# A change to a kernel

A Trainium2 kernel in Tile for eight cores. Each change is traced through the code before it is run; then its result is given, and at the end why.

## The inputs

From the reference program:

~~~python
kernel_name = 'mk_conv_seq_d2_conv_nchw128_bf2295'
~~~

The reference program's inputs, by name, type and shape, before any split over the cores:

~~~text
x: bfloat16 [4, 128, 64, 64]
L0_conv_Wq: bfloat16 [128, 128]
L0_conv_bq: bfloat16 [128]
L0_conv_Wk: bfloat16 [128, 128]
L0_conv_bk: bfloat16 [128]
L0_conv_Wv: bfloat16 [128, 128]
L0_conv_bv: bfloat16 [128]
L0_conv_Wo: bfloat16 [128, 128]
L0_conv_bo: bfloat16 [128]
L0_conv_gamma: bfloat16 [128]
L0_conv_beta: bfloat16 [128]
L1_conv_conv_spatial_w: bfloat16 [128, 128, 3, 3]
L1_conv_conv_spatial_b: bfloat16 [128]
L1_conv_conv_spectral_w: bfloat16 [256, 256, 1, 1]
L1_conv_conv_spectral_b: bfloat16 [256]
L1_conv_in_proj_w: bfloat16 [512, 128]
L1_conv_conv1d_w: bfloat16 [256, 1, 4]
L1_conv_conv1d_b: bfloat16 [256]
L1_conv_x_proj_w: bfloat16 [40, 256]
L1_conv_dt_proj_w: bfloat16 [256, 8]
L1_conv_dt_proj_b: bfloat16 [256]
L1_conv_A_log: bfloat16 [256, 16]
L1_conv_D: bfloat16 [256]
L1_conv_out_proj_w: bfloat16 [128, 256]
~~~

## The kernel

This version passes the check below.

~~~python
import numpy as np
import ml_dtypes
import concourse.bass as bass
import concourse.tile as tile
from concourse import mybir
F32 = mybir.dt.float32
BF16 = mybir.dt.bfloat16
AF = mybir.ActivationFunctionType
OP = mybir.AluOpType
GROUPS = [list(range(8))]
NTOK = 4096
T = 512
NCH = NTOK // T
HT = T // 2
NH = 4
NKB = NTOK // 128
SCALE = 32 ** -0.5
def input_shard_spec():
    return {"x": (("core_a", "core_b"), None, None, None)}
def _constants():
    hk = np.zeros(64)
    for w in range(1, 64, 2):
        hk[w] = 1.0 / np.tan(np.pi * w / 64) / 32
    i = np.arange(64)
    hm = hk[(i[None, :] - i[:, None]) % 64]
    hr = hk[(i[None, :] + i[:, None]) % 64]
    rr = ((i[None, :] + i[:, None]) % 64 == 0).astype(np.float64)
    z = np.zeros((64, 64))
    same = np.block([[hm, z], [z, hm]])
    mir_h = np.block([[z, hr], [hr, z]])
    mir_r = np.block([[z, rr], [rr, z]])
    ident = np.eye(128)
    ones0 = np.zeros((128, 128))
    ones0[0] = 1.0
    delta = np.zeros((128, 128))
    delta[0, 0] = 1.0
    delta[1, :64] = -hk
    cst = np.stack([ident, same, mir_h, mir_r, ones0, delta], axis=1)
    return cst.astype(ml_dtypes.bfloat16)
def kernel(tc, ins, outs):
    nc = tc.nc
    out = outs[0]
    pid = nc.partition_id()
    half = pid % 2
    pair = pid // 2
    nc.scalar.preload_act_table_set("natural_log_exp_and_others")
    cst_dram = nc.inline_tensor(_constants(), name="csts")
    ones512_dram = nc.inline_tensor(
        np.concatenate([np.ones((1, 512)), np.zeros((127, 512))]).astype(ml_dtypes.bfloat16), name="ones512")
    from contextlib import ExitStack
    with ExitStack() as es:
        cpool = es.enter_context(tc.sbuf_pool(name="consts", bufs=1))
        dpool = es.enter_context(tc.tile_pool(name="dram", bufs=2, space=bass.MemoryType.DRAM))
        wpool = es.enter_context(tc.sbuf_pool(name="work", bufs=2))
        spool_cm = tc.sbuf_pool(name="setup", bufs=1)
        spool = spool_cm.__enter__()
        ps_s = es.enter_context(tc.psum_pool(name="ps_s", bufs=2))
        ps_pv = es.enter_context(tc.psum_pool(name="ps_pv", bufs=1))
        ps_y = es.enter_context(tc.psum_pool(name="ps_y", bufs=1))
        ps_o = es.enter_context(tc.psum_pool(name="ps_o", bufs=2))
        def const(shape, dt, name):
            return cpool.tile(shape, dt, name=name, tag=name)
        def psum(name, dt=F32, n=512):
            return ps_o.tile([128, n], dt, name=name, tag="o")
        x_flat = ins["x"][0].rearrange("c h w -> c (h w)")
        xb = spool.tile([128, NTOK], BF16, name="xb", tag="xb", bufs=1)
        for i in range(4):
            nc.sync.dma_start(out=xb[:, i * 1024:(i + 1) * 1024], in_=x_flat[:, i * 1024:(i + 1) * 1024])
        xq = const([128, NCH, HT], BF16, "xq")
        nc.scalar.dma_start(
            out=xq[:],
            in_=x_flat.rearrange("c (k j t) -> c k j t", k=NCH, j=2)[:, :, bass.ds(half, 1), :].rearrange("c k j t -> c k (j t)"))
        wqkvo = const([128, 4, 128], BF16, "wqkvo")
        for i, nm in enumerate("qkvo"):
            nc.scalar.dma_start(out=wqkvo[:, i, :], in_=ins[f"L0_conv_W{nm}"][:, :])
        csts = const([128, 6, 128], BF16, "cst_sb")
        nc.sync.dma_start(out=csts[:], in_=cst_dram[:])
        ident, m_same, m_mirh, m_mirr, ones0, delta = (csts[:, i, :] for i in range(6))
        ones512 = const([128, 512], BF16, "ones512_sb")
        nc.sync.dma_start(out=ones512[:], in_=ones512_dram[:])
        vecs = const([128, 16], BF16, "vecs")
        vecf = const([128, 16], F32, "vecf")
        nc.gpsimd.memset(vecs[:], 0.0)
        col = lambda ap: ap.rearrange("(p o) -> p o", o=1)
        VQ, VK, VV, VG, VB, VSB, VBR, VBI, VDT, VD, VCO, VCX = range(12)
        for i, nm in ((VQ, "L0_conv_bq"), (VK, "L0_conv_bk"), (VV, "L0_conv_bv"), (VG, "L0_conv_gamma"), (VB, "L0_conv_beta"), (VSB, "L1_conv_conv_spatial_b")):
            nc.sync.dma_start(out=vecs[:, i:i + 1], in_=col(ins[nm][:]))
        dyn = lambda ap, h: ap[bass.ds(h * 128, 128)]
        other = 1 - half
        nc.sync.dma_start(out=vecs[:, VDT:VDT + 1], in_=col(dyn(ins["L1_conv_dt_proj_b"], half)))
        nc.sync.dma_start(out=vecs[:, VD:VD + 1], in_=col(dyn(ins["L1_conv_D"], half)))
        nc.vector.tensor_copy(vecf[:], vecs[:])
        kt = const([128, NTOK], BF16, "kt")
        v = const([128, NKB, NH, 33], BF16, "v")
        qt = spool.tile([128, NCH, HT], BF16, name="qt", tag="qt", bufs=1)
        qm = [const([128, NH, HT], BF16, f"qm{k}") for k in range(NCH)]
        nc.gpsimd.memset(v[:, :, :, 32:33], 1.0)
        for k in range(NCH):
            nc.gpsimd.memset(qm[k][:], 0.0)
        for i in range(8):
            pk = psum("pk")
            nc.tensor.matmul(pk[:], lhsT=wqkvo[:, 1, :], rhs=xb[:, i * 512:(i + 1) * 512], start=True, stop=True)
            nc.vector.tensor_scalar(out=kt[:, i * 512:(i + 1) * 512], in0=pk[:], scalar1=vecf[:, VK:VK + 1], scalar2=None, op0=OP.add)
            if i % 2 == 0:
                c = i // 2
                pq = psum("pq")
                nc.tensor.matmul(pq[:], lhsT=wqkvo[:, 0, :], rhs=xq[:, 2 * c:2 * c + 2, :].rearrange("p k t -> p (k t)"), start=True, stop=True)
                nc.vector.tensor_scalar(out=qt[:, 2 * c:2 * c + 2, :].rearrange("p k t -> p (k t)"), in0=pq[:], scalar1=vecf[:, VQ:VQ + 1], scalar2=None, op0=OP.add)
                for k in (2 * c, 2 * c + 1):
                    for h in range(NH):
                        nc.vector.tensor_copy(qm[k][32 * h:32 * h + 32, h, :], qt[32 * h:32 * h + 32, k, :])
            pv_ = psum("pvp")
            for b in range(4):
                nc.tensor.matmul(pv_[:, b * 128:(b + 1) * 128], lhsT=xb[:, (4 * i + b) * 128:(4 * i + b + 1) * 128], rhs=wqkvo[:, 2, :], start=True, stop=True)
            nc.scalar.copy(out=v[:, 4 * i:4 * i + 4, :, 0:32], in_=pv_[:].rearrange("p (b h d) -> p b h d", b=4, h=NH))
        def tr(dst, srcs):
            pt = ps_o.tile([128, len(srcs), 128], BF16, name="ptr", tag="o")
            for i, s in enumerate(srcs):
                p_in, f_in = s.shape
                nc.tensor.transpose(pt[0:f_in, i, 0:p_in], s, ident[0:p_in, 0:p_in])
            nc.vector.tensor_copy(dst, pt[0:dst.shape[0], :, 0:dst.shape[2]])
        stg = lambda shape, dt, name: spool.tile(shape, dt, name=name, tag=name, bufs=1)
        cw = stg([128, 128 * 9], BF16, "cw")
        nc.sync.dma_start(out=cw[:], in_=ins["L1_conv_conv_spatial_w"].rearrange("o c a b -> o (c a b)"))
        sw = stg([128, 2, 2, 128], BF16, "sw")
        for i in range(2):
            nc.sync.dma_start(out=sw[:, i].rearrange("p a b -> p (a b)"),
                              in_=ins["L1_conv_conv_spectral_w"][i * 128:(i + 1) * 128].rearrange("o c a b -> o (c a b)"))
        ipw = stg([128, 3, 128], BF16, "ipw")
        nc.sync.dma_start(out=ipw[:, 0, :], in_=dyn(ins["L1_conv_in_proj_w"], half))
        nc.sync.dma_start(out=ipw[:, 1, :], in_=dyn(ins["L1_conv_in_proj_w"], other))
        nc.sync.dma_start(out=ipw[:, 2, :], in_=ins["L1_conv_in_proj_w"][bass.ds(half * 128 + 256, 128)])
        c1w = stg([128, 2, 4], BF16, "c1w")
        c1f = stg([128, 2, 4], F32, "c1f")
        cbr = stg([1, 2, 128], BF16, "cbr")
        xpw = stg([40, 2, 128], BF16, "xpw")
        opw = stg([128, 128], BF16, "opw")
        for i, h in enumerate((half, other)):
            nc.sync.dma_start(out=c1w[:, i, :], in_=dyn(ins["L1_conv_conv1d_w"], h).rearrange("d o k -> d (o k)"))
            nc.sync.dma_start(out=cbr[:, i, :], in_=dyn(ins["L1_conv_conv1d_b"], h).rearrange("(o d) -> o d", o=1))
            nc.sync.dma_start(out=xpw[:, i, :], in_=ins["L1_conv_x_proj_w"][:, bass.ds(h * 128, 128)])
        nc.sync.dma_start(out=opw[:], in_=ins["L1_conv_out_proj_w"][:, bass.ds(half * 128, 128)])
        dpw = stg([128, 8], BF16, "dpw")
        nc.sync.dma_start(out=dpw[:], in_=dyn(ins["L1_conv_dt_proj_w"], half))
        alog = stg([128, 16], BF16, "alog")
        nc.sync.dma_start(out=alog[:], in_=dyn(ins["L1_conv_A_log"], half))
        nc.vector.tensor_copy(c1f[:], c1w[:])
        aneg = const([128, 16], F32, "aneg")
        nc.scalar.activation(aneg[:], alog[:], AF.Exp)
        nc.vector.tensor_scalar(out=aneg[:], in0=aneg[:], scalar1=-1.0, scalar2=None, op0=OP.mult)
        comb = stg([128, 4, 128], BF16, "comb")
        w11, w12, w21, w22 = sw[:, 0, 0, :], sw[:, 0, 1, :], sw[:, 1, 0, :], sw[:, 1, 1, :]
        for i, (a, b, op) in enumerate(((w12, w21, OP.subtract), (w12, w21, OP.add), (w11, w22, OP.subtract), (w11, w22, OP.add))):
            nc.vector.tensor_tensor(comb[:, i, :], a, b, op)
        nc.vector.tensor_scalar(out=comb[:, 0, :], in0=comb[:, 0, :], scalar1=0.25, scalar2=None, op0=OP.mult)
        nc.vector.tensor_scalar(out=comb[:, 1, :], in0=comb[:, 1, :], scalar1=-0.25, scalar2=None, op0=OP.mult)
        nc.vector.tensor_scalar(out=comb[:, 2:4, :], in0=comb[:, 2:4, :], scalar1=0.25, scalar2=None, op0=OP.mult)
        cwt = stg([128, 9, 128], BF16, "cwt")
        nc.vector.tensor_scalar(out=cwt[:], in0=cw[:].rearrange("p (c t) -> p t c", t=9), scalar1=0.5, scalar2=None, op0=OP.mult)
        nc.vector.tensor_tensor(cwt[:, 4, :], cwt[:, 4, :], comb[:, 3, :], OP.add)
        convw = const([128, 9, 128], BF16, "convw")
        tr(convw[:, 0:4, :], [cwt[:, i, :] for i in range(4)])
        tr(convw[:, 4:8, :], [cwt[:, i, :] for i in range(4, 8)])
        tr(convw[:, 8:9, :], [cwt[:, 8, :]])
        zw = const([128, 3, 128], BF16, "zw")
        tr(zw[:], [comb[:, i, :] for i in range(3)])
        ipk = stg([128, 2, 4, 128], BF16, "ipk")
        for i in range(2):
            for k in range(4):
                nc.vector.tensor_scalar(out=ipk[:, i, k, :], in0=ipw[:, i, :], scalar1=c1f[:, i, k:k + 1], scalar2=None, op0=OP.mult)
        xcw = const([128, 2, 4, 128], BF16, "xcw")
        for i in range(2):
            tr(xcw[:, i], [ipk[:, i, k, :] for k in range(4)])
        zpw = const([128, 1, 128], BF16, "zpw")
        tr(zpw[:], [ipw[:, 2, :]])
        opt = const([128, 1, 128], BF16, "opt")
        tr(opt[:], [opw[:]])
        xpt = const([128, 2, 128], BF16, "xpt")
        nc.gpsimd.memset(xpt[:], 0.0)
        tr(xpt[:, :, 0:40], [xpw[:, 0, :], xpw[:, 1, :]])
        dpt = const([128, 1, 128], BF16, "dpt")
        nc.gpsimd.memset(dpt[:], 0.0)
        tr(dpt[0:8], [dpw[:]])
        cbrow = const([128, 2, 128], BF16, "cbrow")
        nc.gpsimd.memset(cbrow[:], 0.0)
        nc.vector.tensor_copy(cbrow[0:1], cbr[:])
        diagd = const([128, 128], BF16, "diagd")
        nc.vector.tensor_scalar(out=diagd[:], in0=ident, scalar1=vecf[:, VD:VD + 1], scalar2=None, op0=OP.mult)
        hsb = const([128, 1], F32, "hsb")
        nc.vector.tensor_scalar(out=hsb[:], in0=vecf[:, VSB:VSB + 1], scalar1=0.5, scalar2=None, op0=OP.mult)
        sbrow = const([128, 128], BF16, "sbrow")
        nc.gpsimd.memset(sbrow[:], 0.0)
        for i in range(2):
            nc.sync.dma_start(out=sbrow[i:i + 1, :], in_=ins["L1_conv_conv_spectral_b"][i * 128:(i + 1) * 128].rearrange("(o d) -> o d", o=1))
        nc.vector.tensor_scalar(out=sbrow[0:2, :], in0=sbrow[0:2, :], scalar1=0.5, scalar2=None, op0=OP.mult)
        crow = const([128, 128], BF16, "crow")
        nc.gpsimd.memset(crow[:], 0.0)
        bor = stg([1, 128], BF16, "bor")
        nc.sync.dma_start(out=bor[:], in_=ins["L0_conv_bo"].rearrange("(o d) -> o d", o=1))
        bvm = stg([128, 128], BF16, "bvm")
        nc.gpsimd.memset(bvm[:], 0.0)
        nc.vector.tensor_copy(bvm[:, 0:1], vecs[:, VV:VV + 1])
        pc = psum("pc", n=128)
        nc.tensor.matmul(pc[:], lhsT=bvm[:], rhs=wqkvo[:, 3, :], start=True, stop=True)
        nc.vector.tensor_tensor(crow[0:1, :], pc[0:1, :], bor[:], OP.add)
        x1 = const([128, 3 + NTOK], BF16, "x1")
        nc.gpsimd.memset(x1[:, 0:3], 0.0)
        yg = const([128, NTOK], BF16, "yg")
        zt = const([128, 32, 3, 128], BF16, "zt")
        state = const([128, 16], F32, "state")
        nc.gpsimd.memset(state[:], 0.0)
        eps = const([128, 1], F32, "eps")
        nc.gpsimd.memset(eps[:], 1e-5)
        spool_cm.__exit__(None, None, None)
        mpool = es.enter_context(tc.sbuf_pool(name="mamba", bufs=2, reuse_waits="tile"))
        def attention(k):
            pv = ps_pv.tile([128, 2, NH, 33], F32, name="pv", tag="pv")
            for kb in range(NKB):
                s = ps_s.tile([128, NH, HT], F32, name="s", tag="s")
                for hh in range(2):
                    nc.tensor.matmul(s[:, 2 * hh:2 * hh + 2, :], lhsT=kt[:, kb * 128:(kb + 1) * 128],
                                     rhs=qm[k][:, 2 * hh:2 * hh + 2, :], start=True, stop=True)
                p = wpool.tile([128, NH, HT], BF16, name="p", tag="p", bufs=4)
                nc.scalar.activation(p[:], s[:], AF.Exp, scale=SCALE)
                for qb in range(2):
                    for h in range(NH):
                        nc.tensor.matmul(pv[:, qb, h, :], lhsT=p[:, h, qb * 128:(qb + 1) * 128], rhs=v[:, kb, h, :],
                                         start=(kb == 0 and qb == 0 and h == 0), stop=(kb == NKB - 1), skip_group_check=True)
            rec = wpool.tile([128, 2, NH, 1], F32, name="rec", tag="rec")
            nc.vector.reciprocal(rec[:], pv[:, :, :, 32:33])
            on = wpool.tile([128, 2, NH, 32], BF16, name="on", tag="on")
            nc.vector.tensor_tensor(on[:], pv[:, :, :, 0:32], rec[:].broadcast_to([128, 2, NH, 32]), OP.mult)
            ot = wpool.tile([128, 2, 128], BF16, name="ot", tag="ot")
            tr(ot[:], [on[:, qb].rearrange("p h d -> p (h d)") for qb in range(2)])
            yp = psum("yp", n=256)
            for qb in range(2):
                sl = yp[:, qb * 128:(qb + 1) * 128]
                nc.tensor.matmul(sl, lhsT=ot[:, qb, :], rhs=wqkvo[:, 3, :], start=True, stop=False)
                nc.tensor.matmul(sl, lhsT=xq[:, k, qb * 128:(qb + 1) * 128], rhs=ident, start=False, stop=False)
                nc.tensor.matmul(sl, lhsT=ones0, rhs=crow[:], start=False, stop=True)
            st = wpool.tile([128, 2, 6], F32, name="st", tag="st")
            mv = wpool.tile([128, 2, 2], F32, name="mv", tag="mv")
            rs = wpool.tile([128, 2, 1], F32, name="rs", tag="rs")
            for qb in range(2):
                nc.vector.bn_stats(st[:, qb, :], yp[:, qb * 128:(qb + 1) * 128])
                nc.vector.bn_aggr(mv[:, qb, :], st[:, qb, :])
            nc.scalar.activation(rs[:], mv[:, :, 1:2], AF.Ln, bias=eps[:])
            nc.scalar.activation(rs[:], rs[:], AF.Exp, scale=-0.5)
            xn = wpool.tile([128, 2, 128], BF16, name="xn", tag="xn")
            for qb in range(2):
                nc.vector.tensor_scalar(out=xn[:, qb, :], in0=yp[:, qb * 128:(qb + 1) * 128], scalar1=mv[:, qb, 0:1],
                                        scalar2=rs[:, qb, :], op0=OP.subtract, op1=OP.mult)
            xt = ps_o.tile([128, HT], BF16, name="xt", tag="o")
            for qb in range(2):
                nc.tensor.transpose(xt[:, qb * 128:(qb + 1) * 128], xn[:, qb, :], ident)
            xo = wpool.tile([128, HT], BF16, name="xo", tag="xo")
            nc.vector.tensor_scalar(out=xo[:], in0=xt[:], scalar1=vecf[:, VG:VG + 1], scalar2=vecf[:, VB:VB + 1], op0=OP.mult, op1=OP.add)
            xe = wpool.tile([128, 8, HT], BF16, name="xe", tag="xe")
            with tc.collective(replica_groups=GROUPS, shared_outs=[xe[:]], sems=1, stream="x") as cc:
                (recv,) = cc.sems
                inc = cc.remote_dma_broadcast_einops(xe[:], xo[:], remote_sem=recv, repeat="R p f -> S p R f")
                cc.wait_inc(recv, inc, acquire=[xe[:]])
            nc.gpsimd.tensor_copy(x1[:, 3 + k * T:3 + (k + 1) * T], xe[:].rearrange("p (b j) f -> p b (j f)", j=2)[:, bass.ds(pair, 1), :].squeeze(1))
        def mamba(k):
            base = 3 + k * T
            xm = mpool.tile([128, 3, T], BF16, name="xm", tag="xm", bufs=1)
            for i in range(3):
                px = psum("px")
                if i < 2:
                    for j in range(4):
                        nc.tensor.matmul(px[:], lhsT=xcw[:, i, j, :], rhs=x1[:, base - 3 + j:base - 3 + j + T], start=(j == 0), stop=False)
                    nc.tensor.matmul(px[:], lhsT=cbrow[:, i, :], rhs=ones512[:], start=False, stop=True)
                else:
                    nc.tensor.matmul(px[:], lhsT=zpw[:, 0, :], rhs=x1[:, base:base + T], start=True, stop=True)
                nc.vector.tensor_scalar(out=xm[:, i, :], in0=px[:], scalar1=-40.0, scalar2=None, op0=OP.max)
            sg = mpool.tile([128, 3, T], F32, name="sg", tag="sg", bufs=1)
            sb = mpool.tile([128, 3, T], BF16, name="sb", tag="sb", bufs=1)
            nc.scalar.activation(sg[:], xm[:], AF.Exp, scale=-1.0)
            nc.scalar.activation(sg[:], sg[:], AF.Ln, bias=1.0)
            nc.scalar.activation(sb[:], sg[:], AF.Exp, scale=-1.0)
            xs = mpool.tile([128, 3, T], BF16, name="xs", tag="xs", bufs=1)
            nc.vector.tensor_tensor(xs[:], xm[:], sb[:], OP.mult)
            pd = psum("pd")
            for i in range(2):
                nc.tensor.matmul(pd[:], lhsT=xpt[:, i, :], rhs=xs[:, i, :], start=(i == 0), stop=(i == 1))
            xd = mpool.tile([128, T], BF16, name="xd", tag="xd", bufs=1)
            nc.vector.tensor_copy(xd[:], pd[:])
            scr = dpool.tile([32, T], BF16, name="scr", tag="scr")
            nc.sync.dma_start(out=scr[:], in_=xd[8:40, :])
            bct = []
            for g in range(4):
                pr = []
                for w in range(2):
                    t_ = mpool.tile([128, 4, T], BF16, name="bc", tag=f"bc{w}", bufs=3)
                    src = scr[w * 16 + 4 * g:w * 16 + 4 * g + 4, :].rearrange("n t -> (n t)").partition_broadcast(128)
                    nc.sync.dma_start(out=t_[:].rearrange("p n t -> p (n t)"), in_=src)
                    pr.append(t_)
                bct.append(pr)
            pt = psum("pt")
            nc.tensor.matmul(pt[:], lhsT=dpt[:, 0, :], rhs=xd[:], start=True, stop=True)
            dtm = mpool.tile([128, T], F32, name="dtm", tag="dtm", bufs=1)
            nc.vector.tensor_scalar(out=dtm[:], in0=pt[:], scalar1=vecf[:, VDT:VDT + 1], scalar2=40.0, op0=OP.add, op1=OP.min)
            nc.scalar.activation(dtm[:], dtm[:], AF.Exp)
            nc.scalar.activation(dtm[:], dtm[:], AF.Ln, bias=1.0)
            dt = mpool.tile([128, T], F32, name="dt", tag="dt", bufs=1)
            nc.vector.scalar_tensor_tensor(out=dt[:], in0=pt[:], scalar=vecf[:, VDT:VDT + 1], in1=dtm[:], op0=OP.add, op1=OP.max)
            dtx = mpool.tile([128, T], BF16, name="dtx", tag="dtx", bufs=1)
            nc.vector.tensor_tensor(dtx[:], dt[:], xs[:, 0, :], OP.mult)
            py = ps_y.tile([128, T], F32, name="py", tag="py")
            nc.tensor.matmul(py[:], lhsT=diagd[:], rhs=xs[:, 0, :], start=True, stop=False)
            for g in range(4):
                da = mpool.tile([128, 4, T], F32, name="da", tag="da", bufs=2)
                for n in range(4):
                    nc.gpsimd.tensor_scalar(out=da[:, n, :], in0=dt[:], scalar1=aneg[:, 4 * g + n:4 * g + n + 1], scalar2=1.0, op0=OP.mult, op1=OP.mult)
                nc.scalar.activation(da[:], da[:], AF.Exp)
                db = mpool.tile([128, 4, T], BF16, name="db", tag="db")
                eng = nc.gpsimd if g % 2 else nc.vector
                eng.tensor_tensor(db[:], dtx[:].unsqueeze(1).broadcast_to([128, 4, T]), bct[g][0][:], OP.mult)
                h = mpool.tile([128, 4, T], BF16, name="h", tag="h")
                for n in range(4):
                    nc.vector.tensor_tensor_scan(h[:, n, :], da[:, n, :], db[:, n, :], state[:, 4 * g + n:4 * g + n + 1], OP.mult, OP.add)
                nc.gpsimd.tensor_copy(state[:, 4 * g:4 * g + 4], h[:, :, T - 1])
                hc = mpool.tile([128, 4, T], BF16, name="hc", tag="hc")
                nc.vector.tensor_tensor(hc[:], h[:], bct[g][1][:], OP.mult)
                for n in range(4):
                    nc.tensor.matmul(py[:], lhsT=ident, rhs=hc[:, n, :], start=False, stop=(g == 3 and n == 3))
            nc.vector.tensor_tensor(yg[:, k * T:(k + 1) * T], py[:], xs[:, 2, :], OP.mult)
            for t_ in range(4 * k, 4 * k + 4):
                pz = psum("pz", n=384)
                nc.tensor.matmul(pz[:], lhsT=x1[:, 3 + 128 * t_:3 + 128 * (t_ + 1)], rhs=zw[:].rearrange("p a b -> p (a b)"), start=True, stop=True)
                nc.vector.tensor_copy(zt[:, t_].rearrange("p a b -> p (a b)"), pz[:])
        def output(r0, r1):
            n = (r1 - r0) * 64
            po = psum("po", n=n)
            mm = []
            def add(o, lhsT, rhs):
                mm.append((o, lhsT, rhs))
            row = lambda r: (r - r0) * 64
            add(po[:], opt[:, 0, :], yg[:, r0 * 64:r1 * 64])
            for dy in (-1, 0, 1):
                lo, hi = max(r0, -dy), min(r1, 64 - dy)
                if hi <= lo:
                    continue
                for dx in (-1, 0, 1):
                    wgt = convw[:, (dy + 1) * 3 + dx + 1, :]
                    src = x1[:, 3 + (lo + dy) * 64:3 + (hi + dy) * 64]
                    dst = po[:, row(lo):row(hi)]
                    if dx:
                        a, b = (1, 64) if dx < 0 else (0, 63)
                        src = src.rearrange("p (r w) -> p r w", w=64)[:, :, a + dx:b + dx]
                        dst = dst.rearrange("p (r w) -> p r w", w=64)[:, :, a:b]
                    add(dst, wgt, src)
            for t_ in range(32):
                a, b = max(2 * t_, r0), min(2 * t_ + 2, r1)
                if a < b:
                    add(po[:, row(a):row(b)], zt[:, t_, 0, :], m_same[:, (a - 2 * t_) * 64:(b - 2 * t_) * 64])
                pieces = [(0, 0, 64, 128), (63, 63, 0, 64)] if t_ == 0 else [(63 - 2 * t_, 64 - 2 * t_, 0, 128)]
                for ra, rb, ca, cb in pieces:
                    lo, hi = max(ra, r0), min(rb + 1, r1)
                    if lo < hi:
                        cols = slice(ca + (lo - ra) * 64, ca + (hi - ra) * 64)
                        add(po[:, row(lo):row(hi)], zt[:, t_, 1, :], m_mirh[:, cols])
                        add(po[:, row(lo):row(hi)], zt[:, t_, 2, :], m_mirr[:, cols])
            if r0 == 0:
                add(po[:, 0:64], sbrow[:], delta[:, 0:64])
            for i, (o, l, r) in enumerate(mm):
                nc.tensor.matmul(o, lhsT=l, rhs=r, start=(i == 0), stop=(i == len(mm) - 1), skip_group_check=True)
            og = mpool.tile([128, n], BF16, name="og", tag="og")
            nc.vector.tensor_scalar(out=og[:], in0=po[:], scalar1=hsb[:], scalar2=None, op0=OP.add)
            oe = mpool.tile([128, 8, n], BF16, name="oe", tag="oe", bufs=1)
            with tc.collective(replica_groups=GROUPS, shared_outs=[oe[:]], sems=1, stream="o") as cc:
                (recv,) = cc.sems
                inc = cc.remote_dma_broadcast_einops(oe[:], og[:], remote_sem=recv, repeat="R p f -> S p R f")
                cc.wait_inc(recv, inc, acquire=[oe[:]])
            os_ = mpool.tile([128, 4, n], BF16, name="os_", tag="os_", bufs=1)
            pr = oe[:].rearrange("p (b j) f -> p b j f", j=2)
            nc.vector.tensor_tensor(os_[:], pr[:, :, 0, :], pr[:, :, 1, :], OP.add)
            nc.sync.dma_start(out=out.rearrange("b c h w -> c b (h w)")[:, :, r0 * 64:r1 * 64], in_=os_[:])
        rows = lambda g: (max(8 * g - 1, 0), min(8 * g + 7, 64))
        attention(0)
        for k in range(NCH):
            mamba(k)
            if k + 1 < NCH:
                attention(k + 1)
            if k >= 4:
                output(*rows(k))
                if k > 4:
                    output(*rows(8 - k))
        output(*rows(0))
        output(*rows(8))
~~~

## The check

Each version is built for the chip and then run in the instruction-level simulator with its race detector on. The run must end, and the outputs must be finite and agree with the reference within bounds. A version can fail by a data race, a semaphore race, a deadlock, NaN or inf, wrong values, a read of memory that it has not written, or a refusal by the build. The simulator fills memory that was never written with NaN and refuses most reads of bytes that still belong to an earlier tile. Tile gives a tile its slot at its first write; tiles of one tag take their slots in the order in which the code first writes them, while other ready work may be reordered; a deadlock over slots is found when the kernel is built.

## Change 1, to the kernel above

~~~diff
--- before.py
+++ after.py
@@ -9,9 +9,13 @@
 OP = mybir.AluOpType
 GROUPS = [list(range(8))]
 NTOK = 4096
-T = 512
-NCH = NTOK // T
-HT = T // 2
+LENS = [256, 512, 512, 512, 512, 512, 512, 512, 256]
+STARTS = [sum(LENS[:i]) for i in range(len(LENS))]
+NCH = len(LENS)
+TM = max(LENS)
+HM = TM // 2
+NQ = NTOK // 2
+THR = 60.0
 NH = 4
 NKB = NTOK // 128
 SCALE = 32 ** -0.5
@@ -35,7 +39,9 @@
     delta = np.zeros((128, 128))
     delta[0, 0] = 1.0
     delta[1, :64] = -hk
-    cst = np.stack([ident, same, mir_h, mir_r, ones0, delta], axis=1)
+    heads = np.kron(np.eye(4), np.ones((32, 32)))
+    ones = np.ones((128, 128))
+    cst = np.stack([ident, same, mir_h, mir_r, ones0, delta, heads, ones], axis=1)
     return cst.astype(ml_dtypes.bfloat16)
 def kernel(tc, ins, outs):
     nc = tc.nc
@@ -66,16 +72,15 @@
         xb = spool.tile([128, NTOK], BF16, name="xb", tag="xb", bufs=1)
         for i in range(4):
             nc.sync.dma_start(out=xb[:, i * 1024:(i + 1) * 1024], in_=x_flat[:, i * 1024:(i + 1) * 1024])
-        xq = const([128, NCH, HT], BF16, "xq")
-        nc.scalar.dma_start(
-            out=xq[:],
-            in_=x_flat.rearrange("c (k j t) -> c k j t", k=NCH, j=2)[:, :, bass.ds(half, 1), :].rearrange("c k j t -> c k (j t)"))
+        xq = const([128, NQ], BF16, "xq")
+        for st_, ln in zip(STARTS, LENS):
+            nc.gpsimd.dma_start(out=xq[:, st_ // 2:(st_ + ln) // 2], in_=x_flat[:, bass.ds(half * (ln // 2) + st_, ln // 2)])
         wqkvo = const([128, 4, 128], BF16, "wqkvo")
         for i, nm in enumerate("qkvo"):
             nc.scalar.dma_start(out=wqkvo[:, i, :], in_=ins[f"L0_conv_W{nm}"][:, :])
-        csts = const([128, 6, 128], BF16, "cst_sb")
+        csts = const([128, 8, 128], BF16, "cst_sb")
         nc.sync.dma_start(out=csts[:], in_=cst_dram[:])
-        ident, m_same, m_mirh, m_mirr, ones0, delta = (csts[:, i, :] for i in range(6))
+        ident, m_same, m_mirh, m_mirr, ones0, delta, m_heads, m_ones = (csts[:, i, :] for i in range(8))
         ones512 = const([128, 512], BF16, "ones512_sb")
         nc.sync.dma_start(out=ones512[:], in_=ones512_dram[:])
         vecs = const([128, 16], BF16, "vecs")
@@ -92,27 +97,97 @@
         nc.vector.tensor_copy(vecf[:], vecs[:])
         kt = const([128, NTOK], BF16, "kt")
         v = const([128, NKB, NH, 33], BF16, "v")
-        qt = spool.tile([128, NCH, HT], BF16, name="qt", tag="qt", bufs=1)
-        qm = [const([128, NH, HT], BF16, f"qm{k}") for k in range(NCH)]
+        qt = spool.tile([128, NQ], BF16, name="qt", tag="qt", bufs=1)
+        qmt = [const([128, NH, ln // 2], BF16, f"qm{k}") for k, ln in enumerate(LENS)]
         nc.gpsimd.memset(v[:, :, :, 32:33], 1.0)
         for k in range(NCH):
-            nc.gpsimd.memset(qm[k][:], 0.0)
+            nc.gpsimd.memset(qmt[k][:], 0.0)
+        def qproj(a, b):
+            pq = psum("pq")
+            nc.tensor.matmul(pq[:, 0:b - a], lhsT=wqkvo[:, 0, :], rhs=xq[:, a:b], start=True, stop=True)
+            nc.vector.tensor_scalar(out=qt[:, a:b], in0=pq[:, 0:b - a], scalar1=vecf[:, VQ:VQ + 1], scalar2=None, op0=OP.add)
+        def qmask(k, eng):
+            a, b = STARTS[k] // 2, (STARTS[k] + LENS[k]) // 2
+            for h in range(NH):
+                eng.tensor_copy(qmt[k][32 * h:32 * h + 32, h, :], qt[32 * h:32 * h + 32, a:b])
+        qproj(0, LENS[0] // 2)
+        qmask(0, nc.vector)
         for i in range(8):
             pk = psum("pk")
             nc.tensor.matmul(pk[:], lhsT=wqkvo[:, 1, :], rhs=xb[:, i * 512:(i + 1) * 512], start=True, stop=True)
             nc.vector.tensor_scalar(out=kt[:, i * 512:(i + 1) * 512], in0=pk[:], scalar1=vecf[:, VK:VK + 1], scalar2=None, op0=OP.add)
-            if i % 2 == 0:
-                c = i // 2
-                pq = psum("pq")
-                nc.tensor.matmul(pq[:], lhsT=wqkvo[:, 0, :], rhs=xq[:, 2 * c:2 * c + 2, :].rearrange("p k t -> p (k t)"), start=True, stop=True)
-                nc.vector.tensor_scalar(out=qt[:, 2 * c:2 * c + 2, :].rearrange("p k t -> p (k t)"), in0=pq[:], scalar1=vecf[:, VQ:VQ + 1], scalar2=None, op0=OP.add)
-                for k in (2 * c, 2 * c + 1):
-                    for h in range(NH):
-                        nc.vector.tensor_copy(qm[k][32 * h:32 * h + 32, h, :], qt[32 * h:32 * h + 32, k, :])
             pv_ = psum("pvp")
             for b in range(4):
                 nc.tensor.matmul(pv_[:, b * 128:(b + 1) * 128], lhsT=xb[:, (4 * i + b) * 128:(4 * i + b + 1) * 128], rhs=wqkvo[:, 2, :], start=True, stop=True)
-            nc.scalar.copy(out=v[:, 4 * i:4 * i + 4, :, 0:32], in_=pv_[:].rearrange("p (b h d) -> p b h d", b=4, h=NH))
+            nc.vector.tensor_copy(v[:, 4 * i:4 * i + 4, :, 0:32], pv_[:].rearrange("p (b h d) -> p b h d", b=4, h=NH))
+        def later_queries():
+            edges = [LENS[0] // 2]
+            while edges[-1] < NQ:
+                edges.append(min(edges[-1] + 512, NQ))
+            for a, b in zip(edges[:-1], edges[1:]):
+                qproj(a, b)
+            for k in range(1, NCH):
+                qmask(k, nc.gpsimd)
+        flag_i = const([128, 1], mybir.dt.int32, "flag_i")
+        flag_m = const([128, HM], mybir.dt.uint16, "flag_m")
+        oslow = const([128, NQ // 128, 128], BF16, "oslow")
+        def bound():
+            q2 = spool.tile([128, NQ], BF16, name="q2", tag="q2", bufs=1)
+            nc.gpsimd.tensor_tensor(q2[:], qt[:], qt[:], OP.mult)
+            qx = spool.tile([128, 8], F32, name="qx", tag="qx", bufs=1)
+            for i in range(NQ // 512):
+                pn = psum("pn")
+                nc.tensor.matmul(pn[:], lhsT=m_heads, rhs=q2[:, i * 512:(i + 1) * 512], start=True, stop=True)
+                nc.vector.reduce_max(qx[:, i:i + 1], pn[:], axis=mybir.AxisListType.X)
+            nc.vector.reduce_max(qx[:, 4:5], qx[:, 0:4], axis=mybir.AxisListType.X)
+            kx = spool.tile([128, 128], F32, name="kx", tag="kx", bufs=1)
+            nc.vector.tensor_reduce(kx[:, 0:1], kt[:], axis=mybir.AxisListType.X, op=OP.max, apply_absolute_value=True)
+            k2 = spool.tile([128, 128], BF16, name="k2", tag="k2", bufs=1)
+            nc.gpsimd.memset(k2[:], 0.0)
+            nc.vector.tensor_tensor(k2[:, 0:1], kx[:, 0:1], kx[:, 0:1], OP.mult)
+            pn = psum("pn2", n=128)
+            nc.tensor.matmul(pn[:], lhsT=m_heads, rhs=k2[:], start=True, stop=True)
+            nc.vector.tensor_scalar(out=kx[:, 1:2], in0=pn[:, 0:1], scalar1=1e15, scalar2=None, op0=OP.min)
+            nc.vector.tensor_scalar(out=qx[:, 5:6], in0=qx[:, 4:5], scalar1=1e15, scalar2=kx[:, 1:2], op0=OP.min, op1=OP.mult)
+            nc.vector.tensor_scalar(out=k2[:], in0=ident, scalar1=qx[:, 5:6], scalar2=None, op0=OP.mult)
+            pm = psum("pm", n=128)
+            nc.tensor.matmul(pm[:], lhsT=m_ones, rhs=k2[:], start=True, stop=True)
+            nc.vector.reduce_max(kx[:, 2:3], pm[:], axis=mybir.AxisListType.X)
+            nc.vector.tensor_scalar(out=flag_i[:], in0=kx[:, 2:3], scalar1=(THR / SCALE) ** 2, scalar2=None, op0=OP.is_gt)
+            nc.vector.tensor_scalar(out=flag_m[:], in0=kx[:, 2:3].broadcast_to([128, HM]), scalar1=(THR / SCALE) ** 2, scalar2=None, op0=OP.is_gt)
+        def guarded():
+            E = mybir.EngineType
+            fv = nc.values_load(flag_i[0:1, 0:1], engines=[E.PE, E.Activation, E.DVE], min_val=0, max_val=1)
+            with tc.If(fv > 0):
+                for k in range(NCH):
+                    for qb in range(LENS[k] // 256):
+                        blk = STARTS[k] // 256 + qb
+                        for h in range(NH):
+                            q_ = qmt[k][:, h, qb * 128:(qb + 1) * 128]
+                            mx = wpool.tile([128, 10], F32, name="mx", tag="mx")
+                            for j in range(8):
+                                sp = psum("sp")
+                                nc.tensor.matmul(sp[:], lhsT=q_, rhs=kt[:, j * 512:(j + 1) * 512], start=True, stop=True)
+                                nc.vector.reduce_max(mx[:, j:j + 1], sp[:], axis=mybir.AxisListType.X)
+                            nc.vector.reduce_max(mx[:, 8:9], mx[:, 0:8], axis=mybir.AxisListType.X)
+                            nc.vector.tensor_scalar(out=mx[:, 9:10], in0=mx[:, 8:9], scalar1=-SCALE, scalar2=None, op0=OP.mult)
+                            acc = wpool.tile([128, 34], F32, name="acc", tag="acc")
+                            nc.vector.memset(acc[:], 0.0)
+                            for j in range(8):
+                                sp = psum("sp")
+                                nc.tensor.matmul(sp[:], lhsT=q_, rhs=kt[:, j * 512:(j + 1) * 512], start=True, stop=True)
+                                pe_ = wpool.tile([128, 1024], BF16, name="pe_", tag="p", bufs=4)
+                                nc.scalar.activation(pe_[:, 0:512], sp[:], AF.Exp, bias=mx[:, 9:10], scale=SCALE)
+                                tp = ps_o.tile([128, 4, 128], BF16, name="tp", tag="o")
+                                for c in range(4):
+                                    nc.tensor.transpose(tp[:, c, :], pe_[:, c * 128:(c + 1) * 128], ident)
+                                nc.vector.tensor_copy(pe_[:, 512:1024], tp[:].rearrange("p c k -> p (c k)"))
+                                pa = psum("pa", n=64)
+                                for c in range(4):
+                                    nc.tensor.matmul(pa[:, 0:33], lhsT=pe_[:, 512 + c * 128:512 + (c + 1) * 128], rhs=v[:, 4 * j + c, h, :], start=(c == 0), stop=(c == 3))
+                                nc.vector.tensor_tensor(acc[:, 0:33], acc[:, 0:33], pa[:, 0:33], OP.add)
+                            nc.vector.reciprocal(acc[:, 33:34], acc[:, 32:33])
+                            nc.vector.tensor_scalar(out=oslow[:, blk, 32 * h:32 * h + 32], in0=acc[:, 0:32], scalar1=acc[:, 33:34], scalar2=None, op0=OP.mult)
         def tr(dst, srcs):
             pt = ps_o.tile([128, len(srcs), 128], BF16, name="ptr", tag="o")
             for i, s in enumerate(srcs):
@@ -211,121 +286,143 @@
         nc.gpsimd.memset(state[:], 0.0)
         eps = const([128, 1], F32, "eps")
         nc.gpsimd.memset(eps[:], 1e-5)
+        later_queries()
+        bound()
         spool_cm.__exit__(None, None, None)
         mpool = es.enter_context(tc.sbuf_pool(name="mamba", bufs=2, reuse_waits="tile"))
-        def attention(k):
-            pv = ps_pv.tile([128, 2, NH, 33], F32, name="pv", tag="pv")
-            for kb in range(NKB):
-                s = ps_s.tile([128, NH, HT], F32, name="s", tag="s")
-                for hh in range(2):
-                    nc.tensor.matmul(s[:, 2 * hh:2 * hh + 2, :], lhsT=kt[:, kb * 128:(kb + 1) * 128],
-                                     rhs=qm[k][:, 2 * hh:2 * hh + 2, :], start=True, stop=True)
-                p = wpool.tile([128, NH, HT], BF16, name="p", tag="p", bufs=4)
+        def scores(k):
+            hl = LENS[k] // 2
+            nk = HM // hl
+            nb = hl // 128
+            pv = ps_pv.tile([128, nb, NH, 33], F32, name="pv", tag="pv", padded_shape=[128, 2, NH, 33])
+            for kb in range(0, NKB, nk):
+                s = ps_s.tile([128, nk, NH, hl], F32, name="s", tag="s")
+                with tc.high_priority():
+                    if nk == 1:
+                        for hh in range(2):
+                            nc.tensor.matmul(s[:, 0, 2 * hh:2 * hh + 2, :], lhsT=kt[:, kb * 128:(kb + 1) * 128],
+                                             rhs=qmt[k][:, 2 * hh:2 * hh + 2, :], start=True, stop=True)
+                    else:
+                        for j in range(nk):
+                            nc.tensor.matmul(s[:, j], lhsT=kt[:, (kb + j) * 128:(kb + j + 1) * 128], rhs=qmt[k][:], start=True, stop=True)
+                p = wpool.tile([128, nk, NH, hl], BF16, name="p", tag="p", bufs=4)
                 nc.scalar.activation(p[:], s[:], AF.Exp, scale=SCALE)
-                for qb in range(2):
-                    for h in range(NH):
-                        nc.tensor.matmul(pv[:, qb, h, :], lhsT=p[:, h, qb * 128:(qb + 1) * 128], rhs=v[:, kb, h, :],
-                                         start=(kb == 0 and qb == 0 and h == 0), stop=(kb == NKB - 1), skip_group_check=True)
-            rec = wpool.tile([128, 2, NH, 1], F32, name="rec", tag="rec")
+                for j in range(nk):
+                    for qb in range(nb):
+                        for h in range(NH):
+                            nc.tensor.matmul(pv[:, qb, h, :], lhsT=p[:, j, h, qb * 128:(qb + 1) * 128], rhs=v[:, kb + j, h, :],
+                                             start=(kb + j + qb + h == 0), stop=(kb + j == NKB - 1), skip_group_check=True)
+            return pv
+        def finish(k, pv):
+            hl = LENS[k] // 2
+            nb = hl // 128
+            q0 = STARTS[k] // 2
+            wt = lambda shape, dt, name: wpool.tile(shape, dt, name=name, tag=f"{name}{nb}")
+            rec = wt([128, nb, NH, 1], F32, "rec")
             nc.vector.reciprocal(rec[:], pv[:, :, :, 32:33])
-            on = wpool.tile([128, 2, NH, 32], BF16, name="on", tag="on")
-            nc.vector.tensor_tensor(on[:], pv[:, :, :, 0:32], rec[:].broadcast_to([128, 2, NH, 32]), OP.mult)
-            ot = wpool.tile([128, 2, 128], BF16, name="ot", tag="ot")
-            tr(ot[:], [on[:, qb].rearrange("p h d -> p (h d)") for qb in range(2)])
-            yp = psum("yp", n=256)
-            for qb in range(2):
+            on = wt([128, nb, NH, 32], BF16, "on")
+            nc.vector.tensor_tensor(on[:], pv[:, :, :, 0:32], rec[:].broadcast_to([128, nb, NH, 32]), OP.mult)
+            nc.vector.copy_predicated(on[:].rearrange("p b h d -> p (b h d)"), flag_m[:, 0:hl],
+                                      oslow[:, q0 // 128:q0 // 128 + nb, :].rearrange("p b c -> p (b c)"))
+            ot = wt([128, nb, 128], BF16, "ot")
+            tr(ot[:], [on[:, qb].rearrange("p h d -> p (h d)") for qb in range(nb)])
+            yp = psum("yp", n=hl)
+            for qb in range(nb):
                 sl = yp[:, qb * 128:(qb + 1) * 128]
                 nc.tensor.matmul(sl, lhsT=ot[:, qb, :], rhs=wqkvo[:, 3, :], start=True, stop=False)
-                nc.tensor.matmul(sl, lhsT=xq[:, k, qb * 128:(qb + 1) * 128], rhs=ident, start=False, stop=False)
+                nc.tensor.matmul(sl, lhsT=xq[:, q0 + qb * 128:q0 + (qb + 1) * 128], rhs=ident, start=False, stop=False)
                 nc.tensor.matmul(sl, lhsT=ones0, rhs=crow[:], start=False, stop=True)
-            st = wpool.tile([128, 2, 6], F32, name="st", tag="st")
-            mv = wpool.tile([128, 2, 2], F32, name="mv", tag="mv")
-            rs = wpool.tile([128, 2, 1], F32, name="rs", tag="rs")
-            for qb in range(2):
+            st = wt([128, nb, 6], F32, "st")
+            mv = wt([128, nb, 2], F32, "mv")
+            rs = wt([128, nb, 1], F32, "rs")
+            for qb in range(nb):
                 nc.vector.bn_stats(st[:, qb, :], yp[:, qb * 128:(qb + 1) * 128])
                 nc.vector.bn_aggr(mv[:, qb, :], st[:, qb, :])
             nc.scalar.activation(rs[:], mv[:, :, 1:2], AF.Ln, bias=eps[:])
             nc.scalar.activation(rs[:], rs[:], AF.Exp, scale=-0.5)
-            xn = wpool.tile([128, 2, 128], BF16, name="xn", tag="xn")
-            for qb in range(2):
+            xn = wt([128, nb, 128], BF16, "xn")
+            for qb in range(nb):
                 nc.vector.tensor_scalar(out=xn[:, qb, :], in0=yp[:, qb * 128:(qb + 1) * 128], scalar1=mv[:, qb, 0:1],
                                         scalar2=rs[:, qb, :], op0=OP.subtract, op1=OP.mult)
-            xt = ps_o.tile([128, HT], BF16, name="xt", tag="o")
-            for qb in range(2):
+            xt = ps_o.tile([128, hl], BF16, name="xt", tag="o")
+            for qb in range(nb):
                 nc.tensor.transpose(xt[:, qb * 128:(qb + 1) * 128], xn[:, qb, :], ident)
-            xo = wpool.tile([128, HT], BF16, name="xo", tag="xo")
+            xo = wt([128, hl], BF16, "xo")
             nc.vector.tensor_scalar(out=xo[:], in0=xt[:], scalar1=vecf[:, VG:VG + 1], scalar2=vecf[:, VB:VB + 1], op0=OP.mult, op1=OP.add)
-            xe = wpool.tile([128, 8, HT], BF16, name="xe", tag="xe")
-            with tc.collective(replica_groups=GROUPS, shared_outs=[xe[:]], sems=1, stream="x") as cc:
+            xe = wpool.tile([128, 8 * HM], BF16, name="xe", tag="xe", bufs=1)[:, 0:8 * hl].rearrange("p (r f) -> p r f", r=8)
+            with tc.collective(replica_groups=GROUPS, shared_outs=[xe], sems=1, stream="x") as cc:
                 (recv,) = cc.sems
-                inc = cc.remote_dma_broadcast_einops(xe[:], xo[:], remote_sem=recv, repeat="R p f -> S p R f")
-                cc.wait_inc(recv, inc, acquire=[xe[:]])
-            nc.gpsimd.tensor_copy(x1[:, 3 + k * T:3 + (k + 1) * T], xe[:].rearrange("p (b j) f -> p b (j f)", j=2)[:, bass.ds(pair, 1), :].squeeze(1))
+                inc = cc.remote_dma_broadcast_einops(xe, xo[:], remote_sem=recv, repeat="R p f -> S p R f")
+                cc.wait_inc(recv, inc, acquire=[xe])
+            t0 = 3 + STARTS[k]
+            nc.gpsimd.tensor_copy(x1[:, t0:t0 + 2 * hl], xe.rearrange("p (b j) f -> p b (j f)", j=2)[:, bass.ds(pair, 1), :].squeeze(1))
         def mamba(k):
-            base = 3 + k * T
-            xm = mpool.tile([128, 3, T], BF16, name="xm", tag="xm", bufs=1)
+            T = LENS[k]
+            base = 3 + STARTS[k]
+            mt = lambda shape, dt, name, bufs=1: mpool.tile(shape, dt, name=name, tag=name, bufs=bufs, padded_shape=shape[:-1] + [TM])
+            xm = mt([128, 3, T], BF16, "xm")
             for i in range(3):
-                px = psum("px")
+                px = psum("px", n=T)
                 if i < 2:
                     for j in range(4):
                         nc.tensor.matmul(px[:], lhsT=xcw[:, i, j, :], rhs=x1[:, base - 3 + j:base - 3 + j + T], start=(j == 0), stop=False)
-                    nc.tensor.matmul(px[:], lhsT=cbrow[:, i, :], rhs=ones512[:], start=False, stop=True)
+                    nc.tensor.matmul(px[:], lhsT=cbrow[:, i, :], rhs=ones512[:, 0:T], start=False, stop=True)
                 else:
                     nc.tensor.matmul(px[:], lhsT=zpw[:, 0, :], rhs=x1[:, base:base + T], start=True, stop=True)
                 nc.vector.tensor_scalar(out=xm[:, i, :], in0=px[:], scalar1=-40.0, scalar2=None, op0=OP.max)
-            sg = mpool.tile([128, 3, T], F32, name="sg", tag="sg", bufs=1)
-            sb = mpool.tile([128, 3, T], BF16, name="sb", tag="sb", bufs=1)
+            sg = mt([128, 3, T], F32, "sg")
+            xs = mt([128, 3, T], BF16, "xs")
             nc.scalar.activation(sg[:], xm[:], AF.Exp, scale=-1.0)
             nc.scalar.activation(sg[:], sg[:], AF.Ln, bias=1.0)
-            nc.scalar.activation(sb[:], sg[:], AF.Exp, scale=-1.0)
-            xs = mpool.tile([128, 3, T], BF16, name="xs", tag="xs", bufs=1)
-            nc.vector.tensor_tensor(xs[:], xm[:], sb[:], OP.mult)
-            pd = psum("pd")
+            nc.scalar.activation(xs[:], sg[:], AF.Exp, scale=-1.0)
+            nc.vector.tensor_tensor(xs[:], xm[:], xs[:], OP.mult)
+            pd = psum("pd", n=T)
             for i in range(2):
                 nc.tensor.matmul(pd[:], lhsT=xpt[:, i, :], rhs=xs[:, i, :], start=(i == 0), stop=(i == 1))
-            xd = mpool.tile([128, T], BF16, name="xd", tag="xd", bufs=1)
+            xd = mt([128, T], BF16, "xd")
             nc.vector.tensor_copy(xd[:], pd[:])
-            scr = dpool.tile([32, T], BF16, name="scr", tag="scr")
+            scr = dpool.tile([32, T], BF16, name="scr", tag=f"scr{T}")
             nc.sync.dma_start(out=scr[:], in_=xd[8:40, :])
             bct = []
             for g in range(4):
                 pr = []
                 for w in range(2):
-                    t_ = mpool.tile([128, 4, T], BF16, name="bc", tag=f"bc{w}", bufs=3)
-                    src = scr[w * 16 + 4 * g:w * 16 + 4 * g + 4, :].rearrange("n t -> (n t)").partition_broadcast(128)
-                    nc.sync.dma_start(out=t_[:].rearrange("p n t -> p (n t)"), in_=src)
+                    t_ = mt([128, 4, T], BF16, f"bc{w}", 3)
+                    src = scr[w * 16 + 4 * g:w * 16 + 4 * g + 4, :].partition_broadcast(128)
+                    nc.sync.dma_start(out=t_[:], in_=src)
                     pr.append(t_)
                 bct.append(pr)
-            pt = psum("pt")
+            pt = psum("pt", n=T)
             nc.tensor.matmul(pt[:], lhsT=dpt[:, 0, :], rhs=xd[:], start=True, stop=True)
-            dtm = mpool.tile([128, T], F32, name="dtm", tag="dtm", bufs=1)
+            dtm = mt([128, T], F32, "dtm")
             nc.vector.tensor_scalar(out=dtm[:], in0=pt[:], scalar1=vecf[:, VDT:VDT + 1], scalar2=40.0, op0=OP.add, op1=OP.min)
             nc.scalar.activation(dtm[:], dtm[:], AF.Exp)
             nc.scalar.activation(dtm[:], dtm[:], AF.Ln, bias=1.0)
-            dt = mpool.tile([128, T], F32, name="dt", tag="dt", bufs=1)
+            dt = mt([128, T], F32, "dt")
             nc.vector.scalar_tensor_tensor(out=dt[:], in0=pt[:], scalar=vecf[:, VDT:VDT + 1], in1=dtm[:], op0=OP.add, op1=OP.max)
-            dtx = mpool.tile([128, T], BF16, name="dtx", tag="dtx", bufs=1)
+            dtx = mt([128, T], BF16, "dtx")
             nc.vector.tensor_tensor(dtx[:], dt[:], xs[:, 0, :], OP.mult)
             py = ps_y.tile([128, T], F32, name="py", tag="py")
             nc.tensor.matmul(py[:], lhsT=diagd[:], rhs=xs[:, 0, :], start=True, stop=False)
             for g in range(4):
-                da = mpool.tile([128, 4, T], F32, name="da", tag="da", bufs=2)
+                da = mt([128, 4, T], F32, "da", 2)
                 for n in range(4):
                     nc.gpsimd.tensor_scalar(out=da[:, n, :], in0=dt[:], scalar1=aneg[:, 4 * g + n:4 * g + n + 1], scalar2=1.0, op0=OP.mult, op1=OP.mult)
                 nc.scalar.activation(da[:], da[:], AF.Exp)
-                db = mpool.tile([128, 4, T], BF16, name="db", tag="db")
+                db = mt([128, 4, T], BF16, "db", 2)
                 eng = nc.gpsimd if g % 2 else nc.vector
                 eng.tensor_tensor(db[:], dtx[:].unsqueeze(1).broadcast_to([128, 4, T]), bct[g][0][:], OP.mult)
-                h = mpool.tile([128, 4, T], BF16, name="h", tag="h")
+                h = mt([128, 4, T], BF16, "h", 2)
                 for n in range(4):
                     nc.vector.tensor_tensor_scan(h[:, n, :], da[:, n, :], db[:, n, :], state[:, 4 * g + n:4 * g + n + 1], OP.mult, OP.add)
                 nc.gpsimd.tensor_copy(state[:, 4 * g:4 * g + 4], h[:, :, T - 1])
-                hc = mpool.tile([128, 4, T], BF16, name="hc", tag="hc")
+                hc = mt([128, 4, T], BF16, "hc", 2)
                 nc.vector.tensor_tensor(hc[:], h[:], bct[g][1][:], OP.mult)
                 for n in range(4):
                     nc.tensor.matmul(py[:], lhsT=ident, rhs=hc[:, n, :], start=False, stop=(g == 3 and n == 3))
-            nc.vector.tensor_tensor(yg[:, k * T:(k + 1) * T], py[:], xs[:, 2, :], OP.mult)
-            for t_ in range(4 * k, 4 * k + 4):
+            nc.vector.tensor_tensor(yg[:, STARTS[k]:STARTS[k] + T], py[:], xs[:, 2, :], OP.mult)
+        def ztiles(k):
+            for t_ in range(STARTS[k] // 128, (STARTS[k] + LENS[k]) // 128):
                 pz = psum("pz", n=384)
                 nc.tensor.matmul(pz[:], lhsT=x1[:, 3 + 128 * t_:3 + 128 * (t_ + 1)], rhs=zw[:].rearrange("p a b -> p (a b)"), start=True, stop=True)
                 nc.vector.tensor_copy(zt[:, t_].rearrange("p a b -> p (a b)"), pz[:])
@@ -336,7 +433,6 @@
             def add(o, lhsT, rhs):
                 mm.append((o, lhsT, rhs))
             row = lambda r: (r - r0) * 64
-            add(po[:], opt[:, 0, :], yg[:, r0 * 64:r1 * 64])
             for dy in (-1, 0, 1):
                 lo, hi = max(r0, -dy), min(r1, 64 - dy)
                 if hi <= lo:
@@ -363,28 +459,50 @@
                         add(po[:, row(lo):row(hi)], zt[:, t_, 2, :], m_mirr[:, cols])
             if r0 == 0:
                 add(po[:, 0:64], sbrow[:], delta[:, 0:64])
+            add(po[:], opt[:, 0, :], yg[:, r0 * 64:r1 * 64])
             for i, (o, l, r) in enumerate(mm):
                 nc.tensor.matmul(o, lhsT=l, rhs=r, start=(i == 0), stop=(i == len(mm) - 1), skip_group_check=True)
-            og = mpool.tile([128, n], BF16, name="og", tag="og")
+            og = mpool.tile([128, n], BF16, name="og", tag="og", padded_shape=[128, 512])
             nc.vector.tensor_scalar(out=og[:], in0=po[:], scalar1=hsb[:], scalar2=None, op0=OP.add)
-            oe = mpool.tile([128, 8, n], BF16, name="oe", tag="oe", bufs=1)
+            oe = mpool.tile([128, 8, n], BF16, name="oe", tag="oe", bufs=1, padded_shape=[128, 8, 512])
             with tc.collective(replica_groups=GROUPS, shared_outs=[oe[:]], sems=1, stream="o") as cc:
                 (recv,) = cc.sems
                 inc = cc.remote_dma_broadcast_einops(oe[:], og[:], remote_sem=recv, repeat="R p f -> S p R f")
                 cc.wait_inc(recv, inc, acquire=[oe[:]])
-            os_ = mpool.tile([128, 4, n], BF16, name="os_", tag="os_", bufs=1)
+            os_ = mpool.tile([128, 4, n], BF16, name="os_", tag="os_", bufs=1, padded_shape=[128, 4, 512])
             pr = oe[:].rearrange("p (b j) f -> p b j f", j=2)
             nc.vector.tensor_tensor(os_[:], pr[:, :, 0, :], pr[:, :, 1, :], OP.add)
             nc.sync.dma_start(out=out.rearrange("b c h w -> c b (h w)")[:, :, r0 * 64:r1 * 64], in_=os_[:])
-        rows = lambda g: (max(8 * g - 1, 0), min(8 * g + 7, 64))
-        attention(0)
+        def row_groups(k):
+            r1 = (STARTS[k] + LENS[k]) // 64
+            r0 = STARTS[k] // 64
+            last = r1 == 64
+            hi = (max(r0 - 1, 65 - r1), 64 if last else r1 - 1)
+            lo = (65 - r1 if not last else 0, min(65 - r0, hi[0]))
+            split = lambda a, b: [(i, min(i + 8, b)) for i in range(a, b, 8)] if b > a else []
+            return split(*lo), split(*hi)
+        done = []
+        pvt = scores(0)
+        guarded()
+        with tc.high_priority():
+            finish(0, pvt)
         for k in range(NCH):
+            lo, hi = row_groups(k)
+            done += lo + hi
+            last = k == NCH - 1
+            if last:
+                ztiles(k)
+                for r in lo:
+                    output(*r)
             mamba(k)
-            if k + 1 < NCH:
-                attention(k + 1)
-            if k >= 4:
-                output(*rows(k))
-                if k > 4:
-                    output(*rows(8 - k))
-        output(*rows(0))
-        output(*rows(8))
+            if not last:
+                pvt = scores(k + 1)
+                with tc.high_priority():
+                    finish(k + 1, pvt)
+                ztiles(k)
+                for r in lo + hi:
+                    output(*r)
+            else:
+                for r in hi:
+                    output(*r)
+        assert sorted(r for a, b in done for r in range(a, b)) == list(range(64)), done
~~~

### Trace

**1. Inventory, in diff order.**
- Constants: nine chunks, `LENS` 256, 7×512, 256; `TM`=512, `HM`=256, `NQ`=2048. `csts` grows to 8 blocks.
- `xq`: flat [128, 2048], filled by nine gpsimd DMAs.
- Setup: `qt` flat, `qmt` per chunk, `qproj`/`qmask`; the `v` copy moves to DVE; `later_queries`.
- `flag_i`, `flag_m`, `oslow`; `bound()` in the setup pool; `guarded()` under `tc.If`, with tags `p`, `o`, `mx`, `acc`.
- `attention` becomes `scores` and `finish`; `xe` has one buffer; `copy_predicated` is new.
- `mamba`: padded tiles, `sb` removed, `xs` in place, `scr{T}` tags. `ztiles` is separate.
- `output`: the `yg` matmul goes last. New `row_groups` and driver loop.

**2. Chunks and xq.** The starts are 0, 256, 768, ..., 3328, 3840, and 3840+256=4096. The source is `bass.ds(half * (ln // 2) + st_, ln // 2)`. For chunk 1 and half 1 this is 512..767, destination columns 128..383. For chunk 8 it is 3968..4095, destination 1920..2047. Every column of `xq` is written.

**3. Queries.** `qproj(0, 128)` comes first, then edges 128, 640, 1152, 1664, 2048, the last width being 384 inside a 512-column bank. `qmask(0)` reads `qt[..., 0:128]`, already written. Chunk 1 reads 128..383, from the later projection, and is masked on GpSimd. Both operands there are SBUF and start at the same partition, so the ban on GpSimd reaching PSUM is not touched. `later_queries()` and `bound()` precede `spool_cm.__exit__`, so `qt` is alive.

**4. bound().** Are unwritten columns read? `qx[:, 0:4]` has four writers (2048/512), then columns 4 and 5. `kx` columns 0, 1, 2 are each written before use. `k2` is cleared, gets column 0, and is fully rewritten as a diagonal. `m_ones` then spreads each diagonal value to all rows, and the maximum is the same on every partition. `flag_i` and `flag_m` use the same comparison, so branch and mask agree.

**5. guarded().** The branch value is loaded on PE, Activation and DVE, and the body uses exactly `nc.tensor`, `nc.scalar` and `nc.vector`; even the memset is `nc.vector.memset`. There is no collective inside, so cores with different flags cannot part over one. Tag `o` has two slots: `sp` is consumed by the exp, `tp` by the copy, `pa` by the add, never more than two needed. `pe_` is 2048 bytes, equal to `p`. Blocks: chunk 0 gives 0, chunk 1 gives 1 and 2, chunk 8 gives 3840/256=15, so `oslow` is complete when the branch runs.

**6. oslow when the branch is not taken.** `finish` reads `oslow` in `copy_predicated`, and nothing else writes it. Does its NaN fill reach `on`? `flag_m` is then 0 everywhere, so no element is replaced and `on` keeps the finite quotient. The operand stream still touches unwritten bytes; a strict check of operands rather than results would object. The printed lines do not show such a check firing on unselected elements. The risk remains open, though no value carries it forward. Shapes match: mask [128, hl], `on` nb·128=hl, `oslow` nb·128.

**7. PSUM.** `s` is 4096 bytes, two slots: 4 banks; `pv` 1, `py` 1, `o` 2; total 8. For hl=128, nk=2, each `s[:, j]` is 4·128 fp32, exactly one bank. In `pv`, `start=(kb + j + qb + h == 0)` is true once. The Trainium skill's PSUM page says such a start clears the bits of the whole bank and later writes without it overwrite where clear, so the other columns begin correctly.

**8. Output order.** With the `yg` product last, the first matmul may cover part of the columns. For rows 0..4 the first is dy=-1, rows 1..4, strided. Are stale columns accumulated? The same bank-wide clear answers: columns not named have clear bits, and their first matmul overwrites. The final `yg` matmul covers all columns, each already seeded by dy=0, dx=0.

**9. Row groups by hand.** k=0..3 give nothing. k=4: (29,35). k=5: (21,29) and (35,43). k=6: (13,21), (43,51). k=7: (5,13), (51,59). k=8: (0,5), (59,64). The union is 0..63 once, so the assertion holds. Needed data: at k=4 row 34 reads row 35, and row 29 mirrors to 35; chunks end at row 36. At k=7 row 5 mirrors to 59, below 60. At k=8 rows 0..4 need tiles 30 and 31, made by `ztiles(8)` just before, and old `yg`. Rows 59..63 follow `mamba(8)`.

**10. Space, in bytes per partition, each tile rounded to 32.** Consts: `xq` 4096, `wqkvo` 1024, `csts` 2048, `ones512` 1024, `vecs`+`vecf` 96, `kt` 8192, `v` 8448, `qmt` 16384, flags 544, `oslow` 4096, `aneg` 64, `convw` 2304, `zw` 768, `xcw` 2048, `zpw`+`opt` 512, `xpt` 512, `dpt` 256, `cbrow` 512, `diagd` 256, `hsb` 32, `sbrow`+`crow` 512, `x1` 8224, `yg` 8192, `zt` 24576, `state`+`eps` 96: 94816. Work: `p` 8192, nb=2 tags 4416, nb=1 tags 2304, `mx`+`acc` 448, `xe` 4096: 19456. Mamba: `xm`, `xs` 3072 each, `sg` 6144, `xd` 1024, `bc` 24576, `dtm`+`dt` 4096, `dtx` 1024, `da` 16384, `db`, `h`, `hc` 24576, `og` 2048, `oe` 8192, `os_` 4096: 98304. Sum 212576, against about 212,800: about 250 left. The old sum was 211840, so the growth is 736. It fits, narrowly.

**11. xe with one buffer.** Could a peer overwrite `xe` while GpSimd still copies it? The next `xe` is a new tile of the tag and enters `tc.collective(..., shared_outs=[xe])`, whose slot needs the previous `tensor_copy` to `x1` released; Tile's collective has ready signals that peers wait for. Its internals are not printed.

**12. Mamba and slot order.** `xs` is written by ACT, then multiplied in place by DVE, a tracked dependency with identical addresses. `scr` broadcast is [128, 4, T] into `t_[:]`, matching shapes. `finish(k+1)` follows `mamba(k)` in tag `o`, and `mamba(k)` needs only `x1` from `finish(k)`, so no slot cycle arises; high priority does not change tag order.

**13. Weighing.** No certain fault was found. The riskiest new access is the `copy_predicated` read of `oslow` when the branch is skipped, closed in value by the zero `flag_m`; next are the roughly 250 spare bytes and the `tc.If` block. The forecast is a pass, with an objection to unwritten `oslow` the likeliest alternative.

Verdict before the run: it passes the check (chance of passing: 69 in 100).

### Result

The version read memory that it had not written, or went out of bounds.

~~~text
concourse.bass_interp.WorkerFailure: Worker process crashed during simulation: 1 (exit code 1), 2 (exit code 1), 3 (exit code 1), 4 (exit code 1), 5 (exit code 1), 6 (exit code 1), 7 (exit code 1), 8 (exit code 1)
Worker 1 raised RuntimeError: Attempt to read data for sbuf tensor oslow_264 (id: 27) accessed memory that's uninitialized
(The other workers' errors are in this exception's `raised`, and on stderr.)
~~~

## Trying a fix

Step 6 found this read and left it open: with the branch skipped on these inputs, nothing writes `oslow`, yet `copy_predicated` reads it. Worker 1's tensor `oslow_264` is that tile; all eight workers exit. A repair must write every block before the `tc.If`, on both paths.

~~~diff
--- before.py
+++ after.py
@@ -132,4 +132,5 @@
         flag_m = const([128, HM], mybir.dt.uint16, "flag_m")
         oslow = const([128, NQ // 128, 128], BF16, "oslow")
+        nc.gpsimd.memset(oslow[:], 0.0)
         def bound():
             q2 = spool.tile([128, NQ], BF16, name="q2", tag="q2", bufs=1)
~~~

The memset writes all 16 blocks ahead of the branch; a taken branch overwrites them on DVE, which Tile orders after the memset, and a skipped branch leaves zeros that `flag_m` does not select. No tile is added, so the roughly 250 spare bytes stay. The first failure came at the first `finish`, so faults in the single-buffered `xe`, the later `mamba` chunks or the new output order may still be hidden. The build itself has already passed. Chance of passing: 85 in 100.

The patched version passed the check.

The pass confirms that the unwritten `oslow` was the only fault this check met; the patched version was not run on a chip. The memset removes the read of unwritten memory and keeps the guarded path, at the price of one more GpSimd write in the setup. By the code it changes no output: a skipped arm leaves `flag_m` zero, so the zeros are not selected, and a taken arm overwrites every block. It therefore satisfies the check's rule and mends no wrong result that a chip would show. "A repair must write every block before the `tc.If`" is too strong: an Else arm clearing `oslow` would also cover the skipped path. "The first failure came at the first `finish`" is likely, not shown by the message.

## Why change 1 failed

The rule is in the stated check: a read of memory that was never written fails the version. The run shows that it holds for a predicated copy's source even where the mask selects nothing. Before the change no such copy existed: `on` came from `pv` and `rec` alone. By the code, both flags come from one comparison, so a skipped arm should leave the stale bytes unused on a chip; that was not run.

The trace in hindsight. Step 6 found the exact read and its missing writer, and even wrote that "a strict check of operands rather than results would object". It then left the risk open because "the printed lines do not show such a check firing on unselected elements". The stated check already decided it: the predicate governs which elements are stored, while `oslow` is an ordinary input operand. Asking who writes it when `fv` is 0 gives nobody.

Step 13 repeated the error by calling the access "closed in value by the zero `flag_m`"; a zero mask answers a NaN in the output, a different failure.

Step 5's "`oslow` is complete when the branch runs" is true but covers only the taken arm. Step 11 left the single `xe` buffer unclosed; the patched version keeps that line and passes, so it was no fault under this check.

To carry over. When a change adds a rarely taken `tc.If` arm that fills a buffer and a predicated copy outside it that reads the buffer, check that the buffer is written on the skipped path too. A zero mask keeps the values out of the result but does not make the read one of written memory.
